# A change to a kernel

A Trainium2 kernel in raw Bass. Each change is traced through the code before it is run; then its result is given, and at the end why.

## The inputs

From the reference program:

~~~python
kernel_name = 'mk_lm_tower_d1_tok_ids1024_r4_47531c'
~~~

The reference program's inputs, by name, type and shape:

~~~text
x: int32 [32, 128]
L0_tok_weight: float32 [50257, 256]
L0_attn_q_proj: float32 [256, 256]
L0_attn_k_proj: float32 [256, 256]
L0_attn_v_proj: float32 [256, 256]
L0_attn_o_proj: float32 [256, 256]
L0_ffn_wg: float32 [256, 8]
L0_ffn_W1: float32 [8, 256, 1024]
L0_ffn_b1: float32 [8, 1024]
L0_ffn_W2: float32 [8, 1024, 256]
L0_ffn_b2: float32 [8, 256]
~~~

## The kernel

This version passes the check below. Parts that the changes do not touch are left out, as marked.

~~~python
from contextlib import ExitStack
import concourse.bass as bass
from concourse import mybir
P = 128
F32 = mybir.dt.float32
F32R = mybir.dt.float32r
BF16 = mybir.dt.bfloat16
U32 = mybir.dt.uint32
I32 = mybir.dt.int32
ALU = mybir.AluOpType
ACT = mybir.ActivationFunctionType
AX_X = mybir.AxisListType.X
EPS = 1e-5
MASKED = -1e30
RING = 4
UNITS = 8
AHEAD = 6
ROW = 260
class Turn:
    def __init__(self, n, off, period):
        self.n, self.off, self.period = n, off, period
        self.slot = off % period
    def times(self, per, more=0):
        base = per * self.off + more
        return base if isinstance(self.n, int) else self.n * (per * self.period) + base
    def round(self, per, more=0):
        base = per * (self.off // self.period) + more
        return base if isinstance(self.n, int) else self.n * per + base
    def back(self, k):
        return Turn(self.n, self.off - k, self.period)
def wait(engine, semaphore, value):
    if isinstance(value, int) and value <= 0:
        return
    engine.wait_ge(semaphore, value)
def hold(engine, semaphore, value):
    wait(engine, semaphore, value)
    if not isinstance(value, int):
        engine.nop(nofuse=True)
def lm_block(nc, x, table, wq, wk, wv, wo, wg, W1, b1, W2, b2, out):
    NB, S = x.shape
    D = table.shape[1]
    E, _, F = W1.shape
    H, DK = 16, D // 16
    N = NB * S
    CAP = int(N / E * 1.25) + 1
    KC = D // P
    GB = 2
    NG = NB // GB
    GT = GB * S
    QUADS = H // 4
    PARTS = 3
    KS_ROWS = 6 * DK
    SCALE = float(DK) ** -0.5
    NT = 6
    TS = -(-CAP // NT)
    TS += TS % 2
    SL = NT * TS
    NH = SL // 2
    FC = F // P
    NOWHERE = 1 << 20
    assert S == P and TS <= P and NH <= 512
    tab = nc.dram_tensor("token_of_slot", [E * SL, 1], U32)
    rows = nc.dram_tensor("h_rows", [N, ROW], F32)
    qparts = [nc.dram_tensor(f"q_parts{i}", [PARTS, D, GT], BF16) for i in range(RING)]
    kparts = [nc.dram_tensor(f"k_parts{i}", [PARTS, D, GT], BF16) for i in range(RING)]
    outf = out.rearrange("b s d -> (b s) d")
    with ExitStack() as whole:
        def sb_in(scope):
            return lambda name, shape, dt: scope.enter_context(nc.sbuf_tensor(name, shape, dt))
        sb = sb_in(whole)
        def sem(name):
            return whole.enter_context(nc.semaphore(name))
        bank = {n: whole.enter_context(nc.psum_tensor(n, [P, 512], F32))
                for n in ("S0", "S1", "C0", "C1", "PV", "M0", "M1", "M2")}
        bS = [bank["S0"], bank["S1"]]
        bC = [bank["C0"], bank["C1"]]
# ... lines 77 to 80 left out
        halfneg = sb("halfneg", [P, 8], F32)
        idx = sb("idx", [TS, E, NT], U32)
        d_idx = sem("d_idx")
        d_raw = [sem(f"d_raw{q}") for q in range(2)]
        def load_experts(eng, e, q):
            eng.dma_start(raw[q][:, 0:KC * F].rearrange("p (k f) -> p k f", k=KC),
                          W1[bass.ds(e, 1)].rearrange("a (k p) f -> p (a k) f", p=P)).then_inc(d_raw[q], 16)
            eng.dma_start(raw[q][:, KC * F:].rearrange("p (c d) -> p c d", c=FC),
                          W2[bass.ds(e, 1)].rearrange("a (c p) d -> p (a c) d", p=P)).then_inc(d_raw[q], 16)
        attention_phase(nc, sb_in, sem, locals())
        expert_phase(nc, sb_in, sem, locals())
def attention_phase(nc, sb_in, sem, v):
    x, table, wq, wk, wv, wo, wg, b1, b2 = (v[n] for n in ("x", "table", "wq", "wk", "wv", "wo", "wg", "b1", "b2"))
    NB, S, D, E, H, DK, CAP, KC, GB, NG, GT, QUADS = (
        v[n] for n in ("NB", "S", "D", "E", "H", "DK", "CAP", "KC", "GB", "NG", "GT", "QUADS"))
    PARTS, KS_ROWS, SCALE, SL, FC, NOWHERE, N = (
        v[n] for n in ("PARTS", "KS_ROWS", "SCALE", "SL", "FC", "NOWHERE", "N"))
    tab, rows, qparts, kparts, outf, idx, d_idx, NT = (
        v[n] for n in ("tab", "rows", "qparts", "kparts", "outf", "idx", "d_idx", "NT"))
# ... lines 100 to 102 left out
    BIG = float(NOWHERE)
    with ExitStack() as scope:
        sb = sb_in(scope)
# ... lines 106 to 110 left out
        iota8 = sb("iota8", [P, GB, E], F32)
        base = sb("base", [P, E], F32)
        limit = sb("limit", [P, E], F32)
        tid_all = sb("tid_all", [P, NB], U32)
        nowhere = sb("nowhere", [96, E * SL // 96], U32)
        wraw = raw[1][:, 0:4 * KC * D].rearrange("p (m c d) -> p m c d", m=4, c=KC)
        wh = [sb(f"wh{m}", [P, KC, D], F32R) for m in range(4)]
        wl = [sb(f"wl{m}", [P, KC, D], F32R) for m in range(4)]
        wgs = sb("wgs", [P, KC, E], F32)
        bias_raw = sb("bias_raw", [E * (FC + KC), P], F32)
        xi = sb("xi", [NB, S], I32)
        xf = sb("xf", [NB, S], F32)
        idt = sb("idt", [P, NB], U32)
        h = sb("h", [P, NB, ROW], F32)
        st1 = sb("st1", [P, GB, 6], F32)
        mv1 = sb("mv1", [P, GB, 2], F32)
        ve1 = sb("ve1", [P, GB], F32)
        rs1 = sb("rs1", [P, GB], F32)
        xn = sb("xn", [P, GB, D], F32)
        xth = sb("xth", [P, KC, GT], F32R)
        xtl = sb("xtl", [P, KC, GT], F32R)
        qp = sb("qp", [P, PARTS, KC, GT], BF16)
        kp = sb("kp", [P, PARTS, KC, GT], BF16)
        qr = sb("qr", [P, KC, GT], F32)
        kr = sb("kr", [P, KC, GT], F32)
        qs = [sb(f"qs{i}", [KS_ROWS + 1, H, GT], BF16) for i in range(RING)]
        ks = [sb(f"ks{i}", [KS_ROWS + 1, H, GT], BF16) for i in range(RING)]
        va = [sb(f"va{i}", [P, GB, H, 2 * DK], F32) for i in range(RING)]
        mx = [sb(f"mx{i}", [P, H, GB], F32) for i in range(RING)]
        nm = [sb(f"nm{i}", [GB * H, S], BF16) for i in range(RING)]
        pt = [sb(f"pt{i}", [P, 4, S], F32) for i in range(4)]
        osb = [sb(f"os{i}", [P, QUADS, S], F32) for i in range(GB)]
        rec = sb("rec", [P, GB, H], F32)
        on = sb("on", [P, GB, D], F32)
        oth = sb("oth", [P, KC, GT], F32R)
        otl = sb("otl", [P, KC, GT], F32R)
        st2 = sb("st2", [P, GB, 6], F32)
        mv2 = sb("mv2", [P, GB, 2], F32)
        ve2 = sb("ve2", [P, GB], F32)
        xn2 = sb("xn2", [P, GB, D], F32)
        x2t = sb("x2t", [P, KC, GT], F32)
        lmax = sb("lmax", [P, GB], F32)
        leq = sb("leq", [P, GB, E], F32)
        first = sb("first", [P, GB], F32)
        oh = sb("oh", [P, GB, E], BF16)
        dl = sb("dl", [P, GB, E], F32)
        ex = sb("ex", [P, GB, E], F32)
        se = sb("se", [P, GB], F32)
        cn = sb("cn", [P, GB, E], F32)
        over = sb("over", [P, GB, E], F32)
        pl = sb("pl", [P, GB, E], F32)
        pm = sb("pm", [P, GB, E], F32)
        pos = sb("pos", [P, GB], U32)
        tid = sb("tid", [P, GB], U32)
        d_x, d_w, d_c, d_init, d_ones, v_ones = (sem(n) for n in ("d_x", "d_w", "d_c", "d_init", "d_ones", "v_ones"))
        d_g = [sem(f"d_g{i}") for i in range(RING)]
        d_qw, d_kw = sem("d_qw"), sem("d_kw")
        d_q = [sem(f"d_q{i}") for i in range(RING)]
        d_k = [sem(f"d_k{i}") for i in range(RING)]
        d_sh = [sem(f"d_sh{i}") for i in range(RING)]
        d_rows, d_tab = sem("d_rows"), sem("d_tab")
        g_set, g_cst, v_cst = sem("g_set"), sem("g_cst"), sem("v_cst")
        v_xf, pe_id, v_idt, pe_w, a_wh, v_wl = (sem(n) for n in ("v_xf", "pe_id", "v_idt", "pe_w", "a_wh", "v_wl"))
        pe_bias, v_bias = sem("pe_bias"), sem("v_bias")
        pe_T, pe_Q, pe_K, pe_V, pe_S, pe_mT, pe_C, pe_PV, pe_OT, pe_oT, pe_O, pe_x2T, pe_lg, pe_rk = (
            sem("pe_" + n) for n in ("T", "Q", "K", "V", "S", "mT", "C", "PV", "OT", "oT", "O", "x2T", "lg", "rk"))
        a_xth, a_q1, a_q2, a_k1, a_k2, a_V, a_exp, a_nm, a_os, a_oth, a_x2t, a_ex = (
            sem("a_" + n) for n in ("xth", "q1", "q2", "k1", "k2", "V", "exp", "nm", "os", "oth", "x2t", "ex"))
        v_st1, v_mv1, v_ve1, v_xn, v_xtl, v_qr, v_kr, v_mx, v_rec, v_on, v_otl = (
            sem("v_" + n) for n in ("st1", "mv1", "ve1", "xn", "xtl", "qr", "kr", "mx", "rec", "on", "otl"))
        v_h1, v_st2, v_mv2, v_ve2, v_xn2, v_lmax, v_leq, v_first, v_dl, v_se, v_w = (
            sem("v_" + n) for n in ("h1", "st2", "mv2", "ve2", "xn2", "lmax", "leq", "first", "dl", "se", "w"))
        v_oh, v_cn, v_over, v_pl, v_pm, v_base, v_tid, v_pos = (
            sem("v_" + n) for n in ("oh", "cn", "over", "pl", "pm", "base", "tid", "pos"))
        p_q3, p_k3, p_sel, p_rs1, p_rs2 = (sem("p_" + n) for n in ("q3", "k3", "sel", "rs1", "rs2"))
        def group(n, off):
            if isinstance(n, int) and not 0 <= off < NG:
                return None
            return Turn(n, off, RING)
        FIRST = AHEAD + 1
        ROUNDS = (NG - 1 - FIRST) // RING
        AFTER = FIRST + RING * ROUNDS
        LAST = NG + AHEAD
        def steps(eng, step):
            for i in range(FIRST):
                step(0, i)
            with eng.Fori(0, ROUNDS) as n:
                for c in range(RING):
                    step(n, FIRST + c)
            for i in range(AFTER, LAST):
                step(0, i)
        def shift_unit(n, i, s, lag):
            d, u = divmod(s - lag, UNITS)
            return group(n, i + d), u
        S_LAG, C_LAG, PV_LAG = UNITS + 4, 2 * UNITS + 7, 3 * UNITS + 1
        def weight_columns(w, m):
            bank = (bM1, bM2, bS[0], bS[1])[m]
            if m > 1:
                return [(w[:, :, :], bank[:, :].rearrange("p (k d) -> p k d", k=KC))]
            return [(w[:, k, c * P:(c + 1) * P].rearrange("p (d j) -> p d j", d=DK),
                     bank[:, k * D:(k + 1) * D].rearrange("p (j c d) -> p c d j", c=KC, d=DK)[:, c])
                    for k in range(KC) for c in range(KC)]
        block = scope.enter_context(nc.Block())
        @block.sync
        def _(sp):
            sp.dma_start(xi[:, :], x).then_inc(d_x, 16)
            for m, w in enumerate((wq, wk, wv, wo)):
                sp.dma_start(wraw[:, m], w.rearrange("(c p) d -> p c d", p=P)).then_inc(d_w, 16)
            sp.dma_start(wgs[:, :, :], wg.rearrange("(k p) e -> p k e", p=P)).then_inc(d_c, 16)
            sp.dma_start(bias_raw[0:E * FC, :], b1.rearrange("e (c p) -> (e c) p", p=P)).then_inc(d_c, 16)
            sp.dma_start(bias_raw[E * FC:, :], b2.rearrange("e (c p) -> (e c) p", p=P)).then_inc(d_c, 16)
            sp.wait_ge(g_set, 1)
            sp.dma_start(tab[:, :].rearrange("(p n) o -> p (n o)", p=96), nowhere[:, :]).then_inc(d_init, 16)
            sp.wait_ge(v_ones, 1)
            for i in range(RING):
                sp.dma_start(ks[i][KS_ROWS:KS_ROWS + 1, :, :], onesb[0:H * GT // P, :]).then_inc(d_ones, 16)
            load_experts(sp, 0, 0)
            sp.wait_ge(pe_w, 4)
            load_experts(sp, 1, 1)
            def stacks_q(parts, stacked, done):
                at = 0
                for part, times in enumerate((3, 2, 1)):
                    sp.dma_start(stacked[at:at + times * DK, :, :],
                                 parts[part].rearrange("(d h) t -> d h t", d=DK).unsqueeze(0)
                                 .to_broadcast([times, DK, H, GT])).then_inc(done, 16)
                    at += times * DK
            def stacks_k(parts, stacked, done):
                at = 0
                for count in (3, 2, 1):
                    sp.dma_start(stacked[at:at + count * DK, :, :],
                                 parts[0:count].rearrange("a (d h) t -> (a d) h t", d=DK)).then_inc(done, 16)
                    at += count * DK
            def step(n, i):
                g = group(n, i)
                if g:
                    hold(sp, pe_C, g.back(RING - 1).times(UNITS))
                    hold(sp, p_q3, g.times(1, 1))
                    sp.dma_start(qparts[g.slot][:, :, :].rearrange("a (p k) t -> p a (k t)", p=P),
                                 qp[:, :, :, :].rearrange("p a k t -> p a (k t)")).then_inc(d_qw, 16)
                    hold(sp, p_k3, g.times(1, 1))
                    sp.dma_start(kparts[g.slot][:, :, :].rearrange("a (p k) t -> p a (k t)", p=P),
                                 kp[:, :, :, :].rearrange("p a k t -> p a (k t)")).then_inc(d_kw, 16)
                if g:
                    hold(sp, d_qw, g.times(16, 16))
                    stacks_q(qparts[g.slot], qs[g.slot], d_q[g.slot])
                    hold(sp, d_kw, g.times(16, 16))
                    stacks_k(kparts[g.slot], ks[g.slot], d_k[g.slot])
                g = group(n, i - 6)
                if g:
                    hold(sp, v_w, g.times(1, 1))
                    hg = h[:, bass.ds(g.times(GB), GB), :]
                    sp.dma_start(rows[bass.ds(g.times(GT), GT), :].rearrange("(b p) c -> p b c", p=P),
                                 hg).then_inc(d_rows, 16)
                    sp.dma_start(outf[bass.ds(g.times(GT), GT), :].rearrange("(b p) c -> p b c", p=P),
                                 hg[:, :, 0:D]).then_inc(d_rows, 16)
            steps(sp, step)
            sp.wait_ge(d_tab, 32 * NG)
            sp.dma_start(idx[:, :, :], tab[:, :].rearrange("(e p j) o -> p e (j o)", e=E, j=NT)).then_inc(d_idx, 16)
            sp.wait_ge(d_rows, 32 * NG)
        @block.gpsimd
        def _(pool):
            pool.memset(identf[:, :], 0.0).then_inc(g_cst, 1)
            pool.memset(nowhere[:, :], NOWHERE).then_inc(g_set, 1)
            pool.memset(maskb[:, :, :], 0.0).then_inc(g_cst, 1)
            pool.memset(trib[:, :], 1.0).then_inc(g_cst, 1)
            pool.wait_ge(g_cst, 3)
            pool.affine_select(out=identf[:, :], in_=identf[:, :], compare_op=ALU.not_equal, fill=1.0, base=0,
                               pattern=[[-1, P]], channel_multiplier=1).then_inc(g_set, 1)
            pool.affine_select(out=maskb[:, :, :], in_=maskb[:, :, :], compare_op=ALU.is_ge, fill=MASKED, base=0,
                               pattern=[[0, 4], [-1, S]], channel_multiplier=1).then_inc(g_set, 1)
            pool.affine_select(out=trib[:, :], in_=trib[:, :], compare_op=ALU.is_ge, fill=0.0, base=0,
                               pattern=[[1, P]], channel_multiplier=-1).then_inc(g_set, 1)
            pool.iota(eps_of[:, :], pattern=[[0, GB], [1, E]], base=0, channel_multiplier=0).then_inc(g_set, 1)
            pool.iota(tid_all[:, :], pattern=[[P, NB]], base=0, channel_multiplier=1).then_inc(g_set, 1)
            def store_slots(g, b):
                hold(pool, v_tid, g.times(1, 1))
                hold(pool, v_pos, g.times(1, 1))
                pool.indirect_dma_start(out=tab[:, :],
                                        out_offset=bass.IndirectOffsetOnAxis(ap=pos[:, b:b + 1], axis=0),
                                        in_=tid[:, b:b + 1], in_offset=None,
                                        bounds_check=E * SL - 1, oob_is_err=False).then_inc(d_tab, 16)
            def gather(g):
                wait(pool, d_g[g % RING], 16 * GB * (g // RING))
                for b in range(GB * g, GB * g + GB):
                    pool.indirect_dma_start(out=h[:, b, 0:D], out_offset=None, in_=table,
                                            in_offset=bass.IndirectOffsetOnAxis(ap=idt[:, b:b + 1], axis=0)
                                            ).then_inc(d_g[g % RING], 16)
            gathers = list(range(NG))
            pool.wait_ge(v_idt, 1)
            for g in gathers[:2]:
                gather(g)
            del gathers[:2]
            pool.wait_ge(v_cst, 3)
            pool.wait_ge(v_ve1, 1)
            pool.tensor_tensor(rs1[:, :], ve1[:, :], halfneg[:, 0:GB], ALU.pow).then_inc(p_rs1, 1)
            for g in gathers[:1]:
                gather(g)
            del gathers[:1]
            pool.wait_ge(d_init, 16)
            def step(n, i):
                for s in range(UNITS):
                    g, u = shift_unit(n, i, s, C_LAG)
                    if g:
                        buf = pt[u % 4]
                        hold(pool, a_exp, g.times(UNITS, u + 1))
                        pool.affine_select(out=buf[:, :, :], in_=buf[:, :, :], compare_op=ALU.is_ge, fill=0.0,
                                           base=0, pattern=[[0, 4], [1, S]], channel_multiplier=-1
                                           ).then_inc(p_sel, 1)
                    g = group(n, i)
                    if g and s == 2:
                        wait(pool, a_q2, g.times(1, 1))
                        pool.tensor_tensor(qp[:, 2], qr[:, :, :], qp[:, 1], ALU.subtract).then_inc(p_q3, 1)
                    if g and s == 3:
                        wait(pool, a_k2, g.times(1, 1))
                        pool.tensor_tensor(kp[:, 2], kr[:, :, :], kp[:, 1], ALU.subtract).then_inc(p_k3, 1)
                    g = group(n, i + 1)
                    if g and s == 5:
                        wait(pool, v_ve1, g.times(1, 1))
                        pool.tensor_tensor(rs1[:, :], ve1[:, :], halfneg[:, 0:GB], ALU.pow).then_inc(p_rs1, 1)
                    g = group(n, i - 4)
                    if g and s == 7:
                        wait(pool, v_ve2, g.times(1, 1))
                        pool.tensor_tensor(mv2[:, :, 1], ve2[:, :], halfneg[:, 0:GB], ALU.pow).then_inc(p_rs2, 1)
                    g = group(n, i - 6)
                    if g and s in (4, 6):
                        store_slots(g, s // 5)
                    if isinstance(n, int) and gathers and s in (6, 7):
                        gather(gathers.pop(0))
            steps(pool, step)
        @block.scalar
        def _(act):
# ... lines 342 to 346 left out
            def step(n, i):
                def scores(s):
                    g, u = shift_unit(n, i, s, C_LAG)
                    if g:
                        wait(act, pe_C, g.times(UNITS, u + 1))
                        wait(act, pe_PV, g.times(UNITS, u - 3))
                        act.activation(pt[u % 4][:, :, :], bC[u % 2][:, :].rearrange("p (j t) -> p j t", j=4),
                                       ACT.Exp, scale=SCALE).then_inc(a_exp, 1)
                def values(g, b):
                    if g:
                        wait(act, pe_PV, g.times(UNITS, 4 * b + 4))
                        act.activation(osb[b][:, :, :], bPV[:, :].rearrange("p (a t) -> p a t", a=QUADS),
                                       ACT.Copy).then_inc(a_os, 1)
                def first_part(g, done, src, parts, w_done, first_done):
                    wait(act, done, g.times(1, 1))
                    wait(act, w_done, g.times(16))
                    act.activation(parts[:, 0], src[:, :].rearrange("p (k t) -> p k t", k=KC), ACT.Copy
                                   ).then_inc(first_done, 1)
                def second_part(g, rest_done, parts, rest, second_done):
                    wait(act, rest_done, g.times(1, 1))
                    act.activation(parts[:, 1], rest[:, :, :], ACT.Copy).then_inc(second_done, 1)
                def from_bank(dst, src, done, g, signal):
                    wait(act, done, g.times(1, 1))
                    act.activation(dst[:, :, :], src[:, :].rearrange("p (k t) -> p k t", k=KC), ACT.Copy
                                   ).then_inc(signal, 1)
# ... lines 372 to 393 left out
                if g2:
                    wait(act, pe_mT, g2.times(1, 1))
                    act.activation(nm[g2.slot][:, :], bM2[0:GB * H, 0:S], ACT.Copy, scale=-1.0).then_inc(a_nm, 1)
                    hold(act, a_nm, g2.times(1, 1))
                    hold(act, pe_C, g2.back(RING - 1).times(UNITS))
                    act.dma_start(qs[g2.slot][KS_ROWS:KS_ROWS + 1, :, :].rearrange("p h (b t) -> p (h b) t", b=GB),
                                  nm[g2.slot][:, :]).then_inc(d_sh[g2.slot], 16)
# ... lines 401 to 406 left out
                if g0:
                    wait(act, pe_V, g0.times(1, 1))
                    wait(act, pe_PV, g0.back(RING - 1).times(UNITS))
                    act.activation(va[g0.slot][:, :, :, 0:DK].rearrange("p b h d -> p (b h) d"),
                                   bM1[:, :].rearrange("p (c d) -> p c d", d=DK), ACT.Copy).then_inc(a_V, 1)
            steps(act, step)
        @block.tensor
        def _(pe):
            def turn4(dst, src):
                for k in range(KC):
                    for b in range(GB):
                        at = (k * GB + b) * P
                        last = pe.transpose(dst[:, at:at + P], src[:, b, k * P:(k + 1) * P], identf[:, :])
                return last
            pe.wait_ge(g_set, 2)
            pe.wait_ge(v_xf, 1)
# ... lines 423 to 445 left out
            def passes(dst, lhs, rhs):
                pairs = [(a, b) for k in range(KC) for a, b in ((0, 0), (0, 1), (1, 0))]
                for m, (a, b) in enumerate(pairs):
                    k = m // 3
                    last = pe.matmul(dst, lhs[a](k), rhs[b](k), start=(m == 0), stop=(m == len(pairs) - 1))
                return last
            def project(dst, m):
                for c in range(KC):
                    last = passes(dst[:, c * GT:(c + 1) * GT],
                                  [lambda k, w=w, c=c: w[m][:, k, c * P:(c + 1) * P] for w in (wh, wl)],
                                  [lambda k, t=t: t[:, k, :] for t in (xth, xtl)])
                return last
            def turn_values(dst, g, b):
                wait(pe, a_os, g.times(GB, b + 1))
                for a in range(QUADS):
                    last = pe.transpose(dst[:, a * P:(a + 1) * P], osb[b][:, a, :], identf[:, :])
                last.then_inc(pe_OT, 1)
            def step(n, i):
                for s in range(UNITS):
                    g, u = shift_unit(n, i, s, S_LAG)
                    if g:
# ... lines 467 to 470 left out
                        wait(pe, v_mx, g.times(UNITS, u - 1))
                        pe.matmul(dst[:, :], identb[:, :], maskb[:, :, :], start=True, stop=False)
                        for j in range(4):
                            hh = (u % QUADS) * 4 + j
                            last = pe.matmul(dst[:, j * S:(j + 1) * S],
                                             qs[g.slot][0:KS_ROWS, hh, b * S:(b + 1) * S],
                                             ks[g.slot][0:KS_ROWS, hh, b * S:(b + 1) * S],
                                             start=False, stop=(j == 3))
                        last.then_inc(pe_S, 1)
                    g, u = shift_unit(n, i, s, C_LAG)
# ... lines 481 to 492 left out
                    if g and s == 2:
                        wait(pe, v_h1, g.times(1))
                        wait(pe, a_V, g.times(1, 4) if group(n, i - 1) else NG)
                        turn_values(bM1, g, 1)
                    if g and s == 3:
# ... lines 498 to 500 left out
                    if g and s == 2:
                        wait(pe, a_nm, g.back(3).times(1, 1))
                        wait(pe, v_base, g.back(6).times(1, 2))
                        project(bM2, 1).then_inc(pe_K, 1)
                    if g and s == 7:
                        wait(pe, v_h1, g.back(4).times(1, 1))
                        wait(pe, a_V, g.times(1))
                        for b in range(GB):
# ... lines 509 to 513 left out
                    if g and s == 7:
                        wait(pe, v_xn, g.times(1, 1))
                        wait(pe, v_qr, g.times(1))
                        wait(pe, v_on, g.back(4).times(GB, 1))
                        turn4(bM0, xn).then_inc(pe_T, 1)
                    g = group(n, i - 2)
                    if g and s == 4:
                        wait(pe, v_mx, g.times(UNITS, UNITS))
                        wait(pe, a_k1, g.times(1, 3) if group(n, i) else NG)
                        wait(pe, v_kr, g.times(1, 3) if group(n, i) else NG)
                        wait(pe, v_base, g.back(4).times(1, 2))
                        pe.transpose(bM2[0:GB * H, 0:S], mx[g.slot][:, :, :].rearrange("p h b -> p (h b)"), identf[:, :]).then_inc(pe_mT, 1)
                    g = group(n, i - 4)
# ... lines 527 to 535 left out
                    if g and s == 5:
                        wait(pe, v_xn2, g.times(1, 1))
                        wait(pe, v_base, g.times(1, 1))
                        wait(pe, a_nm, g.times(1, 4) if group(n, i - 2) else NG)
                        turn4(bM2, xn2).then_inc(pe_x2T, 1)
                    if g and s == 6:
# ... lines 542 to 548 left out
                    if g and s == 1:
                        wait(pe, v_oh, g.times(1, 1))
                        wait(pe, v_dl, g.times(1, 1))
                        pe.matmul(bM2[:, 0:E], trib[:, :], oh[:, 0, :], start=True, stop=True)
                        pe.matmul(bM2[:, E:2 * E], trib[:, :], oh[:, 1, :], start=True, stop=False)
                        pe.matmul(bM2[:, E:2 * E], onesb[:, :], oh[:, 0, :], start=False, stop=True)
                        pe.matmul(bM2[:, 2 * E:3 * E], onesb[:, :], oh[:, 0, :], start=True, stop=False)
                        pe.matmul(bM2[:, 2 * E:3 * E], onesb[:, :], oh[:, 1, :], start=False, stop=True
                                  ).then_inc(pe_rk, 1)
                    g = group(n, i)
# ... lines 559 to 563 left out
                    if g and s == 6:
                        wait(pe, a_q1, g.times(1, 4) if group(n, i) else NG)
                        wait(pe, v_qr, g.times(1, 4) if group(n, i) else NG)
                        wait(pe, v_on, g.times(GB, -1))
                        turn_values(bM0, g, 0)
# ... lines 569 to 583 left out
        def _(dve):
# ... lines 585 to 596 left out
            dve.wait_ge(g_set, 6)
            dve.tensor_scalar(iota8[:, :, :], eps_of[:, :].rearrange("p (b e) -> p b e", b=GB), -float(E), None,
                              ALU.add).then_inc(v_cst, 1)
            dve.tensor_scalar(base[:, :], eps_of[:, 0:E], float(SL), -1.0, ALU.mult, ALU.add).then_inc(v_base, 1)
            dve.tensor_scalar(limit[:, :], eps_of[:, 0:E], float(SL), float(CAP - 1), ALU.mult, ALU.add
                              ).then_inc(v_cst, 1)
            def low_weights(m):
                dve.wait_ge(a_wh, m + 1)
                for (dst, src), (high, _) in zip(weight_columns(wl[m], m), weight_columns(wh[m], m)):
                    last = dve.tensor_tensor(dst, src, high.bitcast(F32), ALU.subtract)
                last.then_inc(v_wl, 1)
            def stats(g, st, mv, ve, s_st, s_mv, s_ve):
                for b in range(GB):
                    last = dve.bn_stats(st[:, b, :], h[:, bass.ds(g.times(GB, b), 1), 0:D].rearrange("p a d -> p (a d)"))
                last.then_inc(s_st, 1)
                hold(dve, s_st, g.times(1, 1))
                for b in range(GB):
                    last = dve.bn_aggr(mv[:, b, :], st[:, b, :])
                last.then_inc(s_mv, 1)
                wait(dve, s_mv, g.times(1, 1))
                dve.tensor_scalar(ve[:, :], mv[:, :, 1], EPS, None, ALU.add).then_inc(s_ve, 1)
            def normalise(g, dst, mv, rs, done):
                for b in range(GB):
                    last = dve.tensor_scalar(dst[:, b, :],
                                             h[:, bass.ds(g.times(GB, b), 1), 0:D].rearrange("p a d -> p (a d)"),
                                             mv[:, b, 0:1], rs(b), ALU.subtract, ALU.mult)
                last.then_inc(done, 1)
            def stats1(g):
                wait(dve, d_g[g.slot], g.round(16 * GB, 16 * GB))
                hold(dve, v_xn, g.times(1))
                stats(g, st1, mv1, ve1, v_st1, v_mv1, v_ve1)
            def norm1(g):
                wait(dve, p_rs1, g.times(1, 1))
                normalise(g, xn, mv1, lambda b: rs1[:, b:b + 1], v_xn)
# ... lines 631 to 639 left out
            def step(n, i):
                def maxima(s):
                    g, u = shift_unit(n, i, s, S_LAG)
                    if g:
                        wait(dve, pe_S, g.times(UNITS, u + 1))
                        dve.tensor_reduce(mx[g.slot][:, 4 * (u % QUADS):4 * (u % QUADS) + 4, u // QUADS],
                                          bS[u % 2][:, :].rearrange("p (j t) -> p j t", j=4), AX_X, ALU.max
                                          ).then_inc(v_mx, 1)
                def low_part(g, dst, src, high, high_done, signal):
                    wait(dve, high_done, g.times(1, 1))
                    dve.tensor_tensor(dst[:, :, :], src[:, :].rearrange("p (k t) -> p k t", k=KC),
                                      high[:, :, :].bitcast(F32), ALU.subtract).then_inc(signal, 1)
                def rest_of(g, src, parts, rest, first_done, third_done, rest_done):
                    wait(dve, first_done, g.times(1, 1))
                    wait(dve, third_done, g.times(1))
                    dve.tensor_tensor(rest[:, :, :], src[:, :].rearrange("p (k t) -> p k t", k=KC), parts[:, 0],
                                      ALU.subtract).then_inc(rest_done, 1)
                def divide(g, b, bank):
                    src = bank[:, :].rearrange("p (h c) -> p h c", h=H)
                    wait(dve, pe_OT, g.times(GB, b + 1))
                    dve.reciprocal(rec[:, b, :], src[:, :, DK]).then_inc(v_rec, 1)
                    wait(dve, v_rec, g.times(GB, b + 1))
                    dve.tensor_tensor(on[:, b, :].rearrange("p (h d) -> p h d", h=H), src[:, :, 0:DK],
                                      rec[:, b, :].unsqueeze(2).to_broadcast([P, H, DK]), ALU.mult
                                      ).then_inc(v_on, 1)
                def second_norm(g):
                    if g:
                        wait(dve, p_rs2, g.times(1, 1))
                        dve.tensor_copy(h[:, bass.ds(g.times(GB), GB), D + 1:D + 3], mv2[:, :, :])
                        normalise(g, xn2, mv2, lambda b: mv2[:, b, 1:2], v_xn2)
                g0, g3, g4, g5, g6, nxt = (group(n, i - k) for k in (0, 3, 4, 5, 6, -1))
# ... lines 671 to 696 left out
                if g4:
                    wait(dve, pe_O, g4.times(1, 1))
                    hg = h[:, bass.ds(g4.times(GB), GB), 0:D]
                    dve.tensor_tensor(hg, bM1[:, :].rearrange("p (b d) -> p b d", b=GB), hg, ALU.add
                                      ).then_inc(v_h1, 1)
                if nxt:
                    norm1(nxt)
                maxima(6)
                if g3:
                    divide(g3, 0, bM0)
                if g4:
                    wait(dve, v_h1, g4.times(1, 1))
                    hold(dve, v_xn2, g4.times(1))
                    stats(g4, st2, mv2, ve2, v_st2, v_mv2, v_ve2)
                maxima(7)
                if g5:
                    route(g5)
            def spread(t):
                return t[:, :].unsqueeze(2).to_broadcast([P, GB, E])
            def route(g):
                lg = bM2[:, 0:GB * E].rearrange("p (b e) -> p b e", b=GB)
                wait(dve, pe_lg, g.times(1, 1))
                dve.tensor_reduce(lmax[:, :], lg, AX_X, ALU.max).then_inc(v_lmax, 1)
                wait(dve, v_lmax, g.times(1, 1))
                dve.tensor_tensor(leq[:, :, :], lg, spread(lmax), ALU.is_equal).then_inc(v_leq, 1)
                dve.tensor_tensor(dl[:, :, :], lg, spread(lmax), ALU.subtract).then_inc(v_dl, 1)
                wait(dve, v_leq, g.times(2, 1))
                dve.tensor_tensor(leq[:, :, :], leq[:, :, :], iota8[:, :, :], ALU.mult).then_inc(v_leq, 1)
                wait(dve, v_leq, g.times(2, 2))
                dve.tensor_reduce(first[:, :], leq[:, :, :], AX_X, ALU.min).then_inc(v_first, 1)
                wait(dve, v_first, g.times(1, 1))
                dve.tensor_tensor(oh[:, :, :], iota8[:, :, :], spread(first), ALU.is_equal).then_inc(v_oh, 1)
            def weigh(g):
                wait(dve, a_ex, g.times(1, 1))
                dve.tensor_reduce(se[:, :], ex[:, :, :], AX_X, ALU.add).then_inc(v_se, 1)
                wait(dve, v_se, g.times(1, 1))
                dve.reciprocal(h[:, bass.ds(g.times(GB), GB), D], se[:, :]).then_inc(v_w, 1)
            def place(g):
                wait(dve, pe_rk, g.times(1, 1))
                wait(dve, v_base, g.times(1, 1))
                rk = bM2[:, 0:GB * E].rearrange("p (b e) -> p b e", b=GB)
                dve.tensor_tensor(cn[:, :, :], rk, base[:, :].unsqueeze(1).to_broadcast([P, GB, E]), ALU.add
                                  ).then_inc(v_cn, 1)
                wait(dve, v_cn, g.times(1, 1))
                dve.tensor_tensor(base[:, :], bM2[:, GB * E:(GB + 1) * E], base[:, :], ALU.add).then_inc(v_base, 1)
                dve.tensor_tensor(over[:, :, :], cn[:, :, :], limit[:, :].unsqueeze(1).to_broadcast([P, GB, E]),
                                  ALU.is_gt).then_inc(v_over, 1)
                wait(dve, v_over, g.times(1, 1))
                dve.scalar_tensor_tensor(out=pl[:, :, :], in0=over[:, :, :], scalar=BIG, in1=cn[:, :, :],
                                         op0=ALU.mult, op1=ALU.add).then_inc(v_pl, 1)
                wait(dve, v_pl, g.times(1, 1))
                dve.tensor_tensor(pm[:, :, :], pl[:, :, :], oh[:, :, :], ALU.mult).then_inc(v_pm, 1)
                wait(dve, v_pm, g.times(1, 1))
                wait(dve, d_tab, g.times(16 * GB))
                dve.tensor_copy(tid[:, :], tid_all[:, bass.ds(g.times(GB), GB)]).then_inc(v_tid, 1)
                with nc.allow_low_precision(reason="slot numbers are whole and far below 2**24"):
                    dve.tensor_reduce(pos[:, :], pm[:, :, :], AX_X, ALU.add).then_inc(v_pos, 1)
            steps(dve, step)
def expert_phase(nc, sb_in, sem, v):
    D, E, KC, F, FC, SL, NT, TS, NH, N = (v[n] for n in ("D", "E", "KC", "F", "FC", "SL", "NT", "TS", "NH", "N"))
    rows, outf, idx, d_idx = v["rows"], v["outf"], v["idx"], v["d_idx"]
    bS, bC, bPV, bM0, bM1, bM2 = (v[n] for n in ("bS", "bC", "bPV", "bM0", "bM1", "bM2"))
    identf, biases, raw, d_raw, load_experts = (v[n] for n in ("identf", "biases", "raw", "d_raw", "load_experts"))
    up_bank = [bS[0], bS[1], bC[0], bC[1]]
    down_bank = [bPV, bM2]
    turn_bank = [bM0, bM1]
    back_bank = [bC[0], bC[1]]
    NU = 2 * FC
    DOWN = 2 * KC
    TURNS = NT // 2
    PIECES = 8
    PC = 2 * KC * F // PIECES
    assert KC * F == FC * D and TURNS % 2 == 1
    with ExitStack() as scope:
        sb = sb_in(scope)
        idx_in = sb("idx_in", [TS, NT], U32)
        idx_out = sb("idx_out", [TS, NT], U32)
        xs = [sb(f"xs{q}", [TS, NT, ROW], F32) for q in range(2)]
        xn = sb("xne", [TS, NT, D], F32)
        xh = [sb(f"xh{q}", [P, KC, SL], F32R) for q in range(2)]
        xl = [sb(f"xl{q}", [P, KC, SL], F32R) for q in range(2)]
        wh = [sb(f"weh{q}", [P, 2 * KC * F], F32R) for q in range(2)]
        wl = [sb(f"wel{q}", [P, 2 * KC * F], F32R) for q in range(2)]
        gl = [sb(f"gl{i}", [P, NH], F32) for i in range(4)]
        hh = sb("hh", [P, FC, SL], F32R)
        hl = sb("hl", [P, FC, SL], F32R)
        yt = sb("yt", [P, KC, SL], F32)
        ys = [sb(f"ys{j}", [TS, D], F32) for j in range(NT)]
        v_xs0 = sem("v_xs0")
        d_xs = [[sem(f"d_xs{q}_{j}") for j in range(NT)] for q in range(2)]
        d_out = [sem(f"d_out{j}") for j in range(NT)]
        e_turn, e_up, e_down, e_back = sem("e_turn"), sem("e_up"), sem("e_down"), sem("e_back")
        a_xh, a_weh, a_gelu, a_hh, a_yt = (sem("a_" + n) for n in ("xh", "weh", "gelu", "hh", "yt"))
        v_exn, v_xl, v_wel, v_hl, v_ys = (sem("v_" + n) for n in ("exn", "xl", "wel", "hl", "ys"))
        p_in, p_out = sem("p_in"), sem("p_out")
        def expert(n, off):
            if isinstance(n, int) and not 0 <= off < E:
                return None
            return Turn(n, off, 2)
        def steps(eng, step):
            step(0, 0)
            step(0, 1)
            with eng.Fori(0, (E - 4) // 2) as n:
                for c in range(2):
                    step(n, 2 + c)
            step(0, E - 2)
            step(0, E - 1)
        block = scope.enter_context(nc.Block())
        @block.sync
        def _(sp):
            for j in range(NT):
                sp.wait_ge(d_xs[0][j], 16)
            def step(n, i):
                e = expert(n, i + 2)
                if e:
                    hold(sp, a_weh, e.back(1).times(PIECES))
                    hold(sp, v_wel, e.back(1).times(PIECES))
                    load_experts(sp, e.times(1), e.slot)
            steps(sp, step)
            for j in range(NT):
                sp.wait_ge(d_out[j], 16 * E)
        @block.gpsimd
        def _(pool):
            def tokens_in(e):
                if not (isinstance(e.n, int) and e.off == 0):
                    last = e.back(1)
                    for j in range(NT):
                        hold(pool, d_xs[last.slot][j], last.round(16, 16))
                pool.tensor_copy(idx_in[:, :], idx[:, bass.ds(e.times(1), 1), :].rearrange("p a j -> p (a j)")
                                 ).then_inc(p_in, 1)
                hold(pool, p_in, e.times(1, 1))
            def tokens_out(e):
                for j in range(NT):
                    hold(pool, d_out[j], e.times(16))
                pool.tensor_copy(idx_out[:, :], idx[:, bass.ds(e.times(1), 1), :].rearrange("p a j -> p (a j)")
                                 ).then_inc(p_out, 1)
                hold(pool, p_out, e.times(1, 1))
            def fetch(e, j):
                pool.indirect_dma_start(out=xs[e.slot][:, j, :], out_offset=None, in_=rows[:, :],
                                        in_offset=bass.IndirectOffsetOnAxis(ap=idx_in[:, j:j + 1], axis=0),
                                        bounds_check=N - 1, oob_is_err=False).then_inc(d_xs[e.slot][j], 16)
            pool.wait_ge(d_idx, 16)
            pool.wait_ge(v_xs0, 1)
# ... lines 840 to 846 left out
            def step(n, i):
# ... lines 848 to 851 left out
                for j in range(NT):
                    hold(pool, v_ys, e.times(NT, j + 1))
                    pool.indirect_dma_start(out=outf,
                                            out_offset=bass.IndirectOffsetOnAxis(ap=idx_out[:, j:j + 1], axis=0),
                                            in_=ys[j][:, :], in_offset=None,
                                            bounds_check=N - 1, oob_is_err=False).then_inc(d_out[j], 16)
                    if e2:
                        fetch(e2, j)
            steps(pool, step)
        @block.scalar
        def _(act):
            def split(e, c):
                q = e.slot
                wait(act, d_raw[q], e.round(32, 32))
                wait(act, e_down, e.back(1).times(DOWN))
                act.activation(wh[q][:, c * PC:(c + 1) * PC], raw[q][:, c * PC:(c + 1) * PC], ACT.Copy
                               ).then_inc(a_weh, 1)
            def turned(e, r):
                wait(act, e_turn, e.times(TURNS, r + 1))
                act.activation(xh[e.slot][:, :, 2 * r * TS:2 * (r + 1) * TS],
                               turn_bank[r % 2][:, 0:KC * 2 * TS].rearrange("p (k t) -> p k t", k=KC), ACT.Copy
                               ).then_inc(a_xh, 1)
# ... lines 874 to 878 left out
            def step(n, i):
                e, e1 = expert(n, i), expert(n, i + 1)
                def rounded(u):
                    half, f = divmod(u, FC)
                    cols = slice(half * NH, (half + 1) * NH)
                    wait(act, e_down, e.back(1).times(DOWN, (half + 1) * KC))
                    wait(act, a_gelu, e.times(NU, u + 1))
                    act.activation(hh[:, f, cols], gl[u % 4][:, :], ACT.Copy).then_inc(a_hh, 1)
                for u in range(NU):
                    wait(act, e_up, e.times(NU, u + 1))
                    hold(act, v_hl, e.times(NU, u - 3))
                    act.activation(gl[u % 4][:, :], up_bank[u % 4][:, 0:NH], ACT.Gelu,
                                   bias=biases[:, bass.ds(e.times(FC, u % FC), 1)]).then_inc(a_gelu, 1)
                    if u:
                        rounded(u - 1)
                rounded(NU - 1)
                pieces = iter(range(PIECES))
                for v, count in enumerate((3, 2, 2, 1)):
# ... lines 897 to 902 left out
                    act.activation(yt[:, c, half * NH:(half + 1) * NH], down_bank[v % 2][:, 0:NH], ACT.Identity,
                                   bias=biases[:, bass.ds(e.times(KC, E * FC + c), 1)]).then_inc(a_yt, 1)
                    if e1 and v < TURNS:
                        turned(e1, v)
            steps(act, step)
        @block.tensor
        def _(pe):
            def turn(e, r):
                wait(pe, v_exn, e.times(NT, 2 * r + 2))
                wait(pe, v_xl, e.times(TURNS, r // 2))
                for k in range(KC):
                    for j in range(2):
                        at = (k * 2 + j) * TS
                        last = pe.transpose(turn_bank[r % 2][:, at:at + TS], xn[:, 2 * r + j, k * P:(k + 1) * P],
                                            identf[0:TS, 0:TS])
                last.then_inc(e_turn, 1)
            def back(e, j):
                wait(pe, a_yt, e.times(DOWN, KC * (1 + j // (NT // 2))))
                wait(pe, v_ys, e.times(NT, j - 1))
                if j < 2:
                    wait(pe, a_gelu, e.times(NU, NU))
                for c in range(KC):
                    last = pe.transpose(back_bank[j % 2][0:TS, c * P:(c + 1) * P], yt[:, c, j * TS:(j + 1) * TS],
                                        identf[:, :])
                last.then_inc(e_back, 1)
            for r in range(TURNS - 1):
                turn(expert(0, 0), r)
            def step(n, i):
# ... lines 931 to 937 left out
                for u in range(NU):
# ... lines 939 to 949 left out
                    last.then_inc(e_up, 1)
                    if isinstance(n, int) and i == 0 and u == 0:
                        turn(e, TURNS - 1)
                    if e0:
                        for j in ((3, 4), (5,))[u] if u < 2 else ():
                            back(e0, j)
                for v in range(DOWN):
                    half, d = divmod(v, KC)
# ... lines 958 to 966 left out
                    for j in ((), (), (0, 1), (2,))[v]:
                        back(e, j)
                    if e1 and v < TURNS:
                        turn(e1, v)
            steps(pe, step)
            for j in (3, 4, 5):
                back(expert(0, E - 1), j)
        @block.vector
        def _(dve):
            dve.memset(xs[0][:, :, :], 0.0).then_inc(v_xs0, 1)
            def split(e, c):
                q = e.slot
                wait(dve, a_weh, e.times(PIECES, c + 1))
                dve.tensor_tensor(wl[q][:, c * PC:(c + 1) * PC], raw[q][:, c * PC:(c + 1) * PC],
                                  wh[q][:, c * PC:(c + 1) * PC].bitcast(F32), ALU.subtract).then_inc(v_wel, 1)
            def normalise(e, j):
                rows_of = xs[e.slot]
                wait(dve, d_xs[e.slot][j], e.round(16, 16))
                wait(dve, e_turn, e.times(TURNS))
                dve.tensor_scalar(xn[:, j, :], rows_of[:, j, 0:D], rows_of[:, j, D + 1:D + 2],
                                  rows_of[:, j, D + 2:D + 3], ALU.subtract, ALU.mult).then_inc(v_exn, 1)
            def turned(e, r):
                wait(dve, a_xh, e.times(TURNS, r + 1))
                at = slice(2 * r * TS, 2 * (r + 1) * TS)
                dve.tensor_tensor(xl[e.slot][:, :, at],
                                  turn_bank[r % 2][:, 0:KC * 2 * TS].rearrange("p (k t) -> p k t", k=KC),
                                  xh[e.slot][:, :, at].bitcast(F32), ALU.subtract).then_inc(v_xl, 1)
# ... lines 994 to 1009 left out
            def finish(e, j):
                wait(dve, e_back, e.times(NT, j + 1))
                wait(dve, d_out[j], e.times(16))
                dve.scalar_tensor_tensor(out=ys[j][:, :], in0=back_bank[j % 2][0:TS, 0:D],
                                         scalar=xs[e.slot][:, j, D:D + 1], in1=xs[e.slot][:, j, 0:D],
                                         op0=ALU.mult, op1=ALU.add).then_inc(v_ys, 1)
            def step(n, i):
                e, e0, e1 = expert(n, i), expert(n, i - 1), expert(n, i + 1)
# ... lines 1018 to 1040 left out
_INS = ["x", "L0_tok_weight", "L0_attn_q_proj", "L0_attn_k_proj", "L0_attn_v_proj", "L0_attn_o_proj",
        "L0_ffn_wg", "L0_ffn_W1", "L0_ffn_b1", "L0_ffn_W2", "L0_ffn_b2"]
def kernel(**inputs):
# ... lines 1044 to 1046 left out
    from concourse.bass_utils import run_bass_kernel_spmd as _run
    nc = _bacc.Bacc("TRN2", target_bir_lowering=False, num_devices=1)
    arrays, args = {}, []
    for name in _INS:
        a = _np.ascontiguousarray(inputs[name])
        arrays[f"in_{name}_dram"] = a
        args.append(nc.dram_tensor(f"in_{name}_dram", a.shape, _mybir.dt.from_np(a.dtype), kind="ExternalInput").ap())
    nb, s = inputs["x"].shape
    d = inputs["L0_tok_weight"].shape[1]
    args.append(nc.dram_tensor("out_0_dram", (nb, s, d), _mybir.dt.float32, kind="ExternalOutput").ap())
    lm_block(nc, *args)
    r = _run(nc, [arrays], core_ids=[0])
    return r.results[0]["out_0_dram"]
~~~

## The check

Each version is built for the chip and then run in the instruction-level simulator with its race detector on. The run must end, and the outputs must be finite and agree with the reference within bounds. A version can fail by a data race, a semaphore race, a deadlock, NaN or inf, wrong values, a read of memory that it has not written, or a refusal by the build. The simulator fills memory that was never written with NaN and refuses most reads of bytes that still belong to an earlier tile.

## Change 1, to the kernel above

~~~diff
--- before.py
+++ after.py
@@ -160,8 +160,8 @@
         over = sb("over", [P, GB, E], F32)
         pl = sb("pl", [P, GB, E], F32)
         pm = sb("pm", [P, GB, E], F32)
-        pos = sb("pos", [P, GB], U32)
-        tid = sb("tid", [P, GB], U32)
+        pos = [sb(f"pos{i}", [P, GB], U32) for i in range(2)]
+        tid = [sb(f"tid{i}", [P, GB], U32) for i in range(2)]
         d_x, d_w, d_c, d_init, d_ones, v_ones = (sem(n) for n in ("d_x", "d_w", "d_c", "d_init", "d_ones", "v_ones"))
         d_g = [sem(f"d_g{i}") for i in range(RING)]
         d_qw, d_kw = sem("d_qw"), sem("d_kw")
@@ -286,8 +286,8 @@
                 hold(pool, v_tid, g.times(1, 1))
                 hold(pool, v_pos, g.times(1, 1))
                 pool.indirect_dma_start(out=tab[:, :],
-                                        out_offset=bass.IndirectOffsetOnAxis(ap=pos[:, b:b + 1], axis=0),
-                                        in_=tid[:, b:b + 1], in_offset=None,
+                                        out_offset=bass.IndirectOffsetOnAxis(ap=pos[g.slot % 2][:, b:b + 1], axis=0),
+                                        in_=tid[g.slot % 2][:, b:b + 1], in_offset=None,
                                         bounds_check=E * SL - 1, oob_is_err=False).then_inc(d_tab, 16)
             def gather(g):
                 wait(pool, d_g[g % RING], 16 * GB * (g // RING))
@@ -747,10 +747,10 @@
                 wait(dve, v_pl, g.times(1, 1))
                 dve.tensor_tensor(pm[:, :, :], pl[:, :, :], oh[:, :, :], ALU.mult).then_inc(v_pm, 1)
                 wait(dve, v_pm, g.times(1, 1))
-                wait(dve, d_tab, g.times(16 * GB))
-                dve.tensor_copy(tid[:, :], tid_all[:, bass.ds(g.times(GB), GB)]).then_inc(v_tid, 1)
+                wait(dve, d_tab, g.back(1).times(16 * GB))
+                dve.tensor_copy(tid[g.slot % 2][:, :], tid_all[:, bass.ds(g.times(GB), GB)]).then_inc(v_tid, 1)
                 with nc.allow_low_precision(reason="slot numbers are whole and far below 2**24"):
-                    dve.tensor_reduce(pos[:, :], pm[:, :, :], AX_X, ALU.add).then_inc(v_pos, 1)
+                    dve.tensor_reduce(pos[g.slot % 2][:, :], pm[:, :, :], AX_X, ALU.add).then_inc(v_pos, 1)
             steps(dve, step)
 def expert_phase(nc, sb_in, sem, v):
     D, E, KC, F, FC, SL, NT, TS, NH, N = (v[n] for n in ("D", "E", "KC", "F", "FC", "SL", "NT", "TS", "NH", "N"))
~~~

### Trace

1. The diff, hunk by hunk.
- Hunk 1: `pos` and `tid` become lists of two `[P, GB]` U32 SBUF tensors each, `pos0/pos1` and `tid0/tid1`.
- Hunk 2: `store_slots` takes its offsets from `pos[g.slot % 2][:, b:b + 1]` and its source from `tid[g.slot % 2][:, b:b + 1]`; both DMAs still increment the single `d_tab`.
- Hunk 3: in `place`, the wait `d_tab >= g.times(16 * GB)` becomes `d_tab >= g.back(1).times(16 * GB)`, and the writes go to `tid[g.slot % 2]` and `pos[g.slot % 2]`.

2. Names and shapes. Could some use of the old single tensor remain? The printed uses are the two operands in `store_slots` and the two destinations in `place`, and all four now index the list. `pos[k][:, b:b + 1]` is still `[128, 1]` U32, and `tid[k][:, :]` is `[128, 2]`, matching `tid_all[:, bass.ds(g.times(GB), GB)]`. Engines, dtypes and memories do not change. No operand becomes illegal.

3. Space. Each new tensor holds 2 * 4 = 8 bytes per partition, so growth is 16 bytes before any padding. Several allocations are in left-out lines, so a total cannot be formed, and the growth is small.

4. Parity of the slot. RING = 4 and `Turn.slot = off % 4`. In the rolled loop the group number is 4n + off, so its parity is that of off, and `g.slot % 2` equals it. Group 1 has slot 1 and buffer 1; group 4n+4 has slot 0 and buffer 0; group 5 has slot 1 and buffer 1. Across the seams FIRST = 7 and AFTER = 7 + 4 * ROUNDS the offset stays the true group number. Writer and reader of a group therefore choose the same buffer, and consecutive groups alternate.

5. Producer to consumer. `store_slots` holds `v_tid >= g + 1` and `v_pos >= g + 1`. `place(g)` makes the (g+1)-th increment of each. For g = 0 both are 1, for g = 1 both are 2. The first read of either buffer follows its write: `pos0` is written by `place(0)`, `pos1` by `place(1)`. There is no read of unwritten bytes here.

6. Values of the new wait. `g.back(1)` has off - 1 and the same n, and `times(32)` gives 32 * (g - 1).
- g = 0: -32, skipped by `wait`, since it is an int not above zero.
- g = 1: 0, skipped.
- g = 2: 32.
- g = 3: 64.
- Loop: with g at `i - 6`, i = 7 gives off = 1, so the value is n * 128 + 0. For n = 0 that is 0, which passes at once; for n = 1 (group 5) it is 128 = 32 * 4.
- Last group NG - 1: 32 * (NG - 2).
The call site of `place` is in left-out lines; the counts hold for any call site, because they depend only on g. Arithmetically the value is the total of all stores of groups 0 to g-2, which is what reuse of buffer g % 2 needs.

7. Can the wait deadlock? Before `place(g)`, Pool needs only `v_pos >= g - 1` to issue store g-2, and that comes from `place(g-2)`. The new threshold is lower than the old one, so it adds no cycle. The final `sp.wait_ge(d_tab, 32 * NG)` still equals two DMAs per group times 16.

8. Does 32 * (g - 1) on `d_tab` prove that groups 0 to g-2 have landed? This depends on which other increments can be in flight. In the old code, `place(g)` waited for 32 * g before it wrote `pos`, and Pool issued store g only after `v_pos >= g + 1`. So every earlier store had completed before store g was issued. At each wait only the two DMAs of the last group were in flight, and the threshold was their full sum, which no other increments could supply.

9. The same question in the new code, for g = 2.
- `place(0)`: no wait, `v_pos` = 1. Pool issues store 0 b0 and b1, +16 each.
- `place(1)`: threshold 0, no wait, `v_pos` = 2. Pool passes `hold(pool, v_pos, 2)` and issues store 1 b0 and b1, +16 each. Nothing in `store_slots` waits on `d_tab`.
- `place(2)`: waits for `d_tab >= 32`. Four DMAs may be outstanding, with 64 possible increments.
The value 32 can come from store 0 b0 and b1, or from store 0 b0 and store 1 b0, or from partial engine completions of all four.

10. Does queue order on Pool exclude that mix? All four go through Pool's software queue. The Trainium skill's DMA page states that the 16 engines finish independently, that each posts its own +1, and that nothing orders DMAs across engines. It warns of exactly two in-flight DMAs sharing a semaphore, where the later one's early completions fill the count, and calls for one semaphore per in-flight slot. Issue order does not close the question.

11. Could another wait force store 0 to finish before store 1 is issued or before `place(2)`? The printed Pool waits between them are `a_exp`, `a_q2`, `a_k2`, `v_ve1` and `v_ve2`; none descends from a `d_tab` completion. The printed uses of `d_tab` are the increment, this wait and the final one on SP. The printed waits give distance in time, of about one step, but no ordering. Left-out lines of `step` exist on DVE; no printed line among them closes this.

12. Middle trip, group 8: the threshold is 224, while stores 0 to 6 supply 224 and store 7 up to 32 more. Store 7 is issued after `v_pos >= 8`, which `place(7)` gave after `d_tab >= 192`. So store 6 and store 7 can both be outstanding, and 224 may include increments of store 7. The ambiguity repeats on every later trip.

13. Consequence for memory. Once `place(2)` passes early, `dve.tensor_copy(tid[0]...)` and the `tensor_reduce` into `pos[0]` can overwrite bytes that store 0 b1 still reads. That would be a data race, but it follows from the ambiguous wait. Writes into `tab` by several stores in flight are not new in kind: b0 and b1 already ran together.

14. Weighing. Naming, parity, shapes, first writes and liveness all close. What stays open is the `d_tab` wait: from `place(2)` on, its threshold can be met by increments of two different groups' stores. The first fault met is that semaphore wait; the reuse of `pos0/tid0` is its consequence and ranks second. In timing the older store would normally have landed, so wrong values are unlikely to appear first. The forecast is a semaphore race on `d_tab`.

Verdict before the run: it fails with a semaphore race (chance of passing: 9 in 100).

### Result

The version failed with a semaphore race.

~~~text
SemaphoreRace: DVE (I-10652) waits for semaphore $128 d_tab >= 32, which can be met by Pool (I-638) (incremented it to 16), Pool (I-649) (incremented it to 32) and also by Pool (I-709) (incremented it to 48), Pool (I-730) (incremented it to 64): on hardware the wait may pass after either.
~~~

## Trying a fix

Step 9 found it: DVE's `d_tab >= 32` in `place(2)` counts Pool's 16 and 32 (I-638, I-649), but I-709 and I-730, reaching 48 and 64, can supply it. Each buffer needs its own semaphore, which keeps the earlier reuse; the final SP wait must cover both.

~~~diff
--- before.py
+++ after.py
@@ -169,5 +169,6 @@
         d_k = [sem(f"d_k{i}") for i in range(RING)]
         d_sh = [sem(f"d_sh{i}") for i in range(RING)]
-        d_rows, d_tab = sem("d_rows"), sem("d_tab")
+        d_rows = sem("d_rows")
+        d_tab = [sem(f"d_tab{i}") for i in range(2)]
         g_set, g_cst, v_cst = sem("g_set"), sem("g_cst"), sem("v_cst")
         v_xf, pe_id, v_idt, pe_w, a_wh, v_wl = (sem(n) for n in ("v_xf", "pe_id", "v_idt", "pe_w", "a_wh", "v_wl"))
@@ -265,5 +266,6 @@
                                  hg[:, :, 0:D]).then_inc(d_rows, 16)
             steps(sp, step)
-            sp.wait_ge(d_tab, 32 * NG)
+            for i in range(2):
+                sp.wait_ge(d_tab[i], 16 * GB * ((NG + 1 - i) // 2))
             sp.dma_start(idx[:, :, :], tab[:, :].rearrange("(e p j) o -> p e (j o)", e=E, j=NT)).then_inc(d_idx, 16)
             sp.wait_ge(d_rows, 32 * NG)
@@ -289,5 +291,5 @@
                                         out_offset=bass.IndirectOffsetOnAxis(ap=pos[g.slot % 2][:, b:b + 1], axis=0),
                                         in_=tid[g.slot % 2][:, b:b + 1], in_offset=None,
-                                        bounds_check=E * SL - 1, oob_is_err=False).then_inc(d_tab, 16)
+                                        bounds_check=E * SL - 1, oob_is_err=False).then_inc(d_tab[g.slot % 2], 16)
             def gather(g):
                 wait(pool, d_g[g % RING], 16 * GB * (g // RING))
@@ -748,5 +750,5 @@
                 dve.tensor_tensor(pm[:, :, :], pl[:, :, :], oh[:, :, :], ALU.mult).then_inc(v_pm, 1)
                 wait(dve, v_pm, g.times(1, 1))
-                wait(dve, d_tab, g.back(1).times(16 * GB))
+                wait(dve, d_tab[g.slot % 2], g.times(8 * GB, -8 * GB * (g.slot % 2)))
                 dve.tensor_copy(tid[g.slot % 2][:, :], tid_all[:, bass.ds(g.times(GB), GB)]).then_inc(v_tid, 1)
                 with nc.allow_low_precision(reason="slot numbers are whole and far below 2**24"):
~~~

Before `place(g)`, each semaphore receives only stores of its parity through g-2, and store g follows that wait through `v_pos`. The thresholds are 0, 0, 32, 32, 64, 64, exactly those sums; the final waits split 32 * NG. One semaphore is added. The remaining risks are a left-out use of `d_tab` and a fault between neighbouring groups' writes to `tab`, now in flight together; both look smaller than the closed ambiguity. Chance of passing: 88 in 100.

The patched version passed the check.

The run confirms the repair in the simulator; the patched version was not run on a chip. The patch cures the fault: each wait now asks for the full sum of the earlier stores of its own parity. The try's "each semaphore" with "through g-2" holds only for the semaphore that `place(g)` waits on; the other may already receive store g-1, which this wait does not count. It gives up no overlap and keeps both buffers. The left-out use of `d_tab` was named only as a risk, and no fault over neighbouring groups' writes to `tab` was reported.

## Why change 1 failed

The rule is from the Trainium skill's DMA page: where two in-flight DMAs share a semaphore, the later one's engine completions can fill the count meant for the earlier one. The page reports stale reads on trn2, so a chip can be harmed: DVE may overwrite `tid0` or `pos0` under group 0's store (not run). Before the change the threshold 32 * g covered all stores issued so far.

The trace in hindsight. The forecast was right; steps 8 to 10 decided it. The values 32, 128 for group 5, and 224 and 192 for group 8 recount correctly. Step 7 is false in "Pool needs only `v_pos >= g - 1`": `store_slots` also holds `v_tid` at g - 1, and Pool's in-order queue has further waits; the liveness conclusion survives. Step 6's "g = 1: 0, skipped" holds only where n is an int; in the rolled loop the wait is issued with value 0 and passes at once, as the same step says for n = 0, so nothing changes. Step 11's list of "printed Pool waits between them" omits `v_tid >= 2` and `v_pos >= 2`, of which step 9 gives the second, and, if NG is at least 16, the `d_g` wait of a `gather` at i = 6; none descends from a store's completion. Its distance of "about one step" rests on left-out DVE lines. The result settles that no left-out line closes the wait. Step 13's overwrite was not reported; the patched version lacks it, since each buffer's wait covers all its earlier stores.

To carry over. When double buffering relaxes a wait on a DMA semaphore by one group, check whether the newer group's DMAs can be issued before the counted ones have landed and add to the same count; if so, the wait is ambiguous, and giving each buffer's DMAs their own semaphore and threshold is a cure.
